# A change to a kernel

A Trainium2 kernel in raw Bass. Each change is traced through the code before it is run; then its result is given, and at the end why.

## The inputs

The reference program's inputs, by name, type and shape:

~~~text
L0_attn_x: float32 [8, 512, 128]
L0_attn_ln_g: float32 [128]
L0_attn_ln_b: float32 [128]
L0_attn_w_qkv: float32 [128, 384]
L0_attn_b_qkv: float32 [384]
L0_attn_w_rel: float32 [8, 16]
L0_attn_w_out: float32 [128, 128]
L0_attn_b_out: float32 [128]
L0_ffn_router_w: float32 [8, 128]
L0_ffn_W1: float32 [8, 128, 512]
L0_ffn_b1: float32 [8, 512]
L0_ffn_W2: float32 [8, 512, 128]
L0_ffn_b2: float32 [8, 128]
L1_attn_W_B: float32 [128, 128]
L1_attn_b_B: float32 [128]
L1_attn_W_C: float32 [128, 128]
L1_attn_b_C: float32 [128]
L1_attn_W_dt1: float32 [128, 32]
L1_attn_b_dt1: float32 [32]
L1_attn_W_dt2: float32 [32, 128]
L1_attn_b_dt2: float32 [128]
L1_attn_omega_base: float32 [128]
L1_attn_D: float32 [128]
L1_attn_W_out: float32 [128, 128]
L1_attn_b_out: float32 [128]
L1_ffn_gate_w: float32 [16, 128]
L1_ffn_w1: float32 [16, 128, 64]
L1_ffn_w2: float32 [16, 64, 128]
L1_ffn_w3: float32 [16, 128, 64]
L1_ffn_ws1: float32 [128, 128]
L1_ffn_ws2: float32 [128, 128]
L1_ffn_ws3: float32 [128, 128]
L2_attn_wq: float32 [128, 64]
L2_attn_bq: float32 [64]
L2_attn_wk: float32 [128, 64]
L2_attn_bk: float32 [64]
L2_attn_wv: float32 [128, 64]
L2_attn_bv: float32 [64]
L2_attn_wo: float32 [64, 128]
L2_attn_bo: float32 [128]
L2_ffn_Wg: float32 [128, 8]
L2_ffn_bg: float32 [8]
L2_ffn_W1: float32 [8, 128, 128]
L2_ffn_b1: float32 [8, 128]
L2_ffn_W2: float32 [8, 128, 128]
L2_ffn_b2: float32 [8, 128]
L3_attn_u: float32 [128, 16]
L3_attn_v: float32 [128, 16]
L3_attn_decay_logit: float32 [16]
L3_attn_alpha_logit: float32 [16]
L3_attn_k_base_gate_logit: float32 []
L3_attn_k_base_kernel: float32 [4]
L3_attn_proj_w: float32 [128, 128]
L3_attn_proj_b: float32 [128]
L3_attn_norm1_w: float32 [128]
L3_attn_norm2_w: float32 [128]
L3_attn_mlp_w1: float32 [128, 512]
L3_attn_mlp_b1: float32 [512]
L3_attn_mlp_w2: float32 [512, 128]
L3_attn_mlp_b2: float32 [128]
L3_ffn_wg: float32 [128, 8]
L3_ffn_W: float32 [8, 128, 128]
L3_ffn_b: float32 [8, 128]
~~~

## The kernel

This version passes the check below. Parts that the changes do not touch are left out, as marked.

~~~python
import numpy as np
import concourse.bass as bass
from concourse import mybir
from contextlib import ExitStack
FP = mybir.dt.float32
BF = mybir.dt.bfloat16
I32 = mybir.dt.int32
ACT = mybir.ActivationFunctionType
ALU = mybir.AluOpType
AX = mybir.AxisListType
B, S, D = 8, 512, 128
P = 128
# ... lines 13 to 15 left out
class Net:
    def __init__(self, nc, ctx):
# ... lines 18 to 22 left out
        self.ident = sb("ident", [P, P])
# ... lines 24 to 26 left out
class Scope:
# ... lines 28 to 30 left out
    def sb(self, name, shape, dt=FP):
        return self.ctx.enter_context(self.nc.sbuf_tensor(f"{self.tag}_{name}", shape, dt))
    def ps(self, name, shape=(P, 512), dt=FP):
        return self.ctx.enter_context(self.nc.psum_tensor(f"{self.tag}_{name}", list(shape), dt))
    def sem(self, name):
        handle = self.nc.alloc_semaphore(name=f"{self.tag}_{name}")
# ... lines 37 to 46 left out
def normalise_and_route(nc, net, tag, w, r, tables, kept, prefetch, fetched):
    with ExitStack() as ctx:
# ... lines 49 to 60 left out
        l_done, lT_done = p.sem("l_done"), p.sem("lT_done")
        g_done, lg_done = p.sem("g_done"), p.sem("lg_done")
        block = ctx.enter_context(nc.Block())
        n_loaded = 16
        def wait(eng, sem, n):
            if n > 0:
                eng.wait_ge(sem, n)
        def side_by_side(*stages):
            for c in range(-3, B):
                for f, k in stages:
                    if 0 <= c + k < B:
                        f(c + k)
        @block.sync
        def _(sp):
            sp.dma_start(wt[:, :], w).then_inc(loaded, 16)
            for dst, src in prefetch:
                sp.dma_start(dst, src).then_inc(fetched, 16)
            for c in range(B):
                sp.wait_ge(xn_done, c + 1)
                sp.dma_start(kept.rearrange("(t p) d -> p t d", p=P)[:, TC * c:TC * (c + 1), :],
                             xn[c][:, :, :]).then_inc(rows_kept, 16)
            sp.wait_ge(rows_kept, 16 * B)
        @block.gpsimd
        def _(pool):
            tables.fill(r, made)
        @block.vector
        def _(v):
            v.wait_ge(std_done, 1)
            nc.vector.reciprocal(net.rstd[:, :], std[:, :])
            v.drain()
            def norm(c):
                for k in range(TC):
                    t = TC * c + k
                    last = nc.vector.tensor_scalar(xn[c][:, k, :], net.x[:, t, :], net.stat[:, t, 0:1],
                                                   net.rstd[:, t:t + 1], ALU.subtract, ALU.mult)
                last.then_inc(xn_done, 1)
            def take_logits(c):
                v.wait_ge(g_done, c + 1)
                nc.vector.tensor_copy(lg[:, TC * c:TC * c + TC, :], gps[c % 2][:, :, :]).then_inc(lg_done, 1)
            side_by_side((norm, 3), (take_logits, 0))
            v.wait_ge(made, 1)
            v.drain()
            first_best(nc, v, r.lg, r.m, r.eq, r.idx, r.oh, r.iota, E)
            nc.vector.tensor_tensor(sh[:, :, :], r.lg[:, :, :], bcast(r.m[:, :], E), ALU.subtract).then_inc(shifted, 1)
            v.wait_ge(exped, 1)
            nc.vector.tensor_reduce(r.idx[:, :], sh[:, :, :], AX.X, ALU.add)
            v.drain()
            nc.vector.reciprocal(r.prob[:, :], r.idx[:, :])
        @block.tensor
        def _(pe):
            pe.wait_ge(loaded, n_loaded)
            def turn(c):
                pe.wait_ge(xn_done, c + 1)
                wait(pe, xT_done, c - 1)
                for k in range(TC):
                    last = nc.tensor.transpose(tps[c % 2][:, k * P:(k + 1) * P], xn[c][:, k, :], net.ident[:, :])
                last.then_inc(t_done, 1)
            def logits(c):
                pe.wait_ge(xT_done, c + 1)
                wait(pe, lT_done, c - 1)
                nc.tensor.matmul(lps[c % 2][0:E, :], wt[:, :], net.xT[:, c * S:(c + 1) * S],
                                 start=True, stop=True).then_inc(l_done, 1)
            def turn_logits(c):
                pe.wait_ge(lT_done, c + 1)
                wait(pe, lg_done, c - 1)
                for k in range(TC):
                    last = nc.tensor.transpose(gps[c % 2][:, k, :], lT[c % 2][:, k * P:(k + 1) * P], net.ident[0:E, 0:E])
                last.then_inc(g_done, 1)
            side_by_side((turn, 2), (logits, 1), (turn_logits, 0))
        @block.scalar
        def _(act):
            nc.scalar.activation(std[:, :], net.stat[:, :, 1], ACT.Sqrt, bias=net.epst[:, 0:1]).then_inc(std_done, 1)
            act.wait_ge(loaded, n_loaded)
            def copy_tokens(c):
                act.wait_ge(t_done, c + 1)
                nc.scalar.activation(net.xT[:, c * S:(c + 1) * S], tps[c % 2][:, :], ACT.Copy).then_inc(xT_done, 1)
            def copy_logits(c):
                act.wait_ge(l_done, c + 1)
                wait(act, g_done, c - 1)
                nc.scalar.activation(lT[c % 2][:, :], lps[c % 2][0:E, :], ACT.Copy).then_inc(lT_done, 1)
# ... lines 141 to 146 stand in the diff
    nc.vector.tensor_reduce(m[:, :], lg[:, :, :], AX.X, ALU.max)
    v.drain()
    nc.vector.tensor_tensor(eq[:, :, :], lg[:, :, :], bcast(m[:, :], E), ALU.is_equal)
    v.drain()
    nc.vector.scalar_tensor_tensor(eq[:, :, :], eq[:, :, :], float(-E), iota[:, :, :], ALU.mult, ALU.add)
    v.drain()
    nc.vector.tensor_reduce(idx[:, :], eq[:, :, :], AX.X, ALU.min)
    v.drain()
    return nc.vector.tensor_tensor(onehot[:, :, :], eq[:, :, :], bcast(idx[:, :], E), ALU.is_equal)
class Router:
    def __init__(self, nc, ctx, tag, E):
        p = Scope(nc, ctx, tag)
        self.E = E
        self.lg, self.eq, self.oh = p.sb("lg", [P, NT, E]), p.sb("eq", [P, NT, E]), p.sb("onehot", [P, NT, E])
        self.gate, self.iota = p.sb("gate", [P, NT, E]), p.sb("iota", [P, NT, E])
        self.m, self.idx, self.prob = p.sb("m", [P, NT]), p.sb("idx", [P, NT]), p.sb("prob", [P, NT])
def over_tiles(v, n):
    return v.unsqueeze(1).to_broadcast([v.shape[0], n, v.shape[1]])
class RouteTables:
    ROUNDS, K = 14, 4
    def __init__(self, nc, ctx, n_tiles):
        p = Scope(nc, ctx, "m0t")
        self.nc, self.n_tiles = nc, n_tiles
        self.tri, self.filled = p.sb("tri", [P, P]), p.sem("filled")
        self.step, self.tile, self.number = p.sb("step", [P, NT]), p.sb("tile", [P, n_tiles]), p.sb("number", [P, NT])
        self.slot, self.part = p.sb("slot", [P, P]), p.sb("part", [P, 1])
        self.digit, self.steps = p.sb("digit", [P, self.K]), p.sb("steps", [P, self.ROUNDS, self.K])
    def fill(self, r, made):
        pool, io = self.nc.gpsimd, dict(allow_small_or_imprecise_dtypes=True)
        pool.memset(self.tri[:, :], 1.0).then_inc(self.filled, 1)
        pool.iota(r.iota[:, :, :], pattern=[[0, NT], [1, r.E]], base=0, channel_multiplier=0, **io)
        pool.iota(self.step[:, :], pattern=[[P, NT]], base=0, channel_multiplier=0, **io)
        pool.iota(self.tile[:, :], pattern=[[1, self.n_tiles]], base=0, channel_multiplier=0, **io)
        pool.iota(self.slot[:, :], pattern=[[1, P]], base=0, channel_multiplier=0, **io)
        pool.iota(self.part[:, :], pattern=[[0, 1]], base=0, channel_multiplier=1, **io)
        pool.iota(self.number[:, :], pattern=[[1, NT]], base=0, channel_multiplier=0, **io)
        pool.iota(self.digit[:, :], pattern=[[1, self.K]], base=0, channel_multiplier=0, **io)
        for i in range(self.ROUNDS):
            pool.memset(self.steps[:, i, :], 0.5 / 4 ** i)
        pool.wait_ge(self.filled, 1)
        pool.affine_select(out=self.tri[:, :], in_=self.tri[:, :], compare_op=ALU.is_ge, fill=0.0,
                           base=-1, pattern=[[1, P]], channel_multiplier=-1).then_inc(made, 1)
def prefix_steps(nc, p, E, net, tri):
    tot, scan = p.sb("tot", [P, NT, E]), p.sb("scan", [P, NT, E])
    wps, tps = p.ps("wps", [P, NT, E]), p.ps("tps", [P, NT, E])
    mask_ready, counted = p.sem("mask_ready"), p.sem("counted")
    def on_tensor(pe, mask):
        pe.wait_ge(mask_ready, 1)
        flat = mask.rearrange("p t e -> p (t e)")
        nc.tensor.matmul(wps[:, :, :].rearrange("p t e -> p (t e)"), tri[:, :], flat, start=True, stop=True)
        nc.tensor.matmul(tps[:, :, :].rearrange("p t e -> p (t e)"), net.ones[:, :], flat,
                         start=True, stop=True).then_inc(counted, 1)
    def on_vector(v, loc, total=None):
        v.drain()
        v.sem_inc(mask_ready, 1)
        v.wait_ge(counted, 1)
        nc.vector.tensor_copy(tot[:, :, :], tps[:, :, :])
        v.drain()
        for e in range(E):
            nc.vector.tensor_tensor_scan(scan[:, :, e], net.ones[:, 0:NT], tot[:, :, e], 0.0, ALU.mult, ALU.add)
        v.drain()
        if total is not None:
            nc.vector.tensor_copy(total, scan[:, NT - 1, :])
            v.drain()
        nc.vector.tensor_tensor(scan[:, :, :], scan[:, :, :], tot[:, :, :], ALU.subtract)
        v.drain()
        nc.vector.tensor_tensor(loc, scan[:, :, :], wps[:, :, :], ALU.add)
        v.drain()
    return on_tensor, on_vector
def capacity_by_probability(nc, net, r, cap, tag, ahead, tables):
    E, TH = r.E, P // r.E
    rounds, K, digit = tables.ROUNDS, tables.K, tables.digit
    with ExitStack() as ctx:
        p = Scope(nc, ctx, tag + "_cap")
        key, cmp, loc = p.sb("key", [P, NT, E]), p.sb("cmp", [P, NT, E]), p.sb("loc", [P, NT, E])
        own, same = p.sb("own", [P, E]), p.sb("same", [P, TH, E])
        kT, gtT, eqT = p.sb("kT", [P, 2 * P]), p.sb("gtT", [P, 2 * P]), p.sb("eqT", [P, 2 * P])
        over = [p.sb(f"over{k}", [P, 2 * P]) for k in range(1, K)]
        jump, cand = p.sb("jump", [P, K]), p.sb("cand", [P, K])
        part, passed, t = p.sb("part", [P, K - 1]), p.sb("passed", [P, K - 1]), p.sb("t", [P, 1])
# ... lines 227 to 239 left out
        def _(sp):
# ... lines 241 to 244 left out
        def _(pe):
            pe.wait_ge(key_ready, 1)
            for h in range(2):
                last = nc.tensor.transpose(kps[:, h * P:(h + 1) * P], flat(key)[:, h * P:(h + 1) * P], net.ident[:, :])
# ... lines 249 to 255 left out
            for m, ps in ((gtT, gps), (eqT, eps)):
                for h in range(2):
                    last = nc.tensor.transpose(ps[:, h * P:(h + 1) * P], m[:, h * P:(h + 1) * P], net.ident[:, :])
# ... lines 259 to 261 left out
        def _(v):
# ... lines 263 to 265 left out
            nc.vector.tensor_reduce(own[:, :], net.ident[:, :].rearrange("p (t e) -> p e t", e=E), AX.X, ALU.add).then_inc(own_done, 1)
# ... lines 267 to 327 left out
def relative_attention(nc, net, d):
# ... lines 329 to 343 left out
    with ExitStack() as ctx:
# ... lines 345 to 410 left out
        before = mps_before()
# ... lines 412 to 442 left out
        def _(sp):
# ... lines 444 to 493 left out
        def _(pool):
# ... lines 495 to 524 left out
            nc.gpsimd.memset(net.ident[:, :], 0.0).then_inc(zeroed, 1)
            nc.gpsimd.memset(tiny[:, :], LN_EPS * LN_EPS).then_inc(zeroed, 1)
            pool.wait_ge(zeroed, 1)
            nc.gpsimd.affine_select(out=net.ident[:, :], in_=net.ident[:, :], compare_op=ALU.not_equal, fill=1.0,
# ... lines 529 to 561 left out
        def _(pe):
# ... lines 563 to 582 left out
            def turn_maxima(u):
                n = SLOTS * u + NS
                pe.wait_ge(a_used, NS * (u + 1))
                nc.tensor.transpose(aps[n % 3][0:NS, 0:P], nm[u % 2][:, :], net.ident[:, :]).then_inc(a_ready, 1)
# ... lines 587 to 602 left out
            def turn_outputs(u):
                pe.wait_ge(ot_copied, u + 1)
                claim("outputs", u)
                for q in range(TC):
                    last = nc.tensor.transpose(mps[:, q * P:(q + 1) * P], OT[u % 2][:, q * P:(q + 1) * P], net.ident[:, :])
                last.then_inc(ott_done, 1)
            def turn_sequence(b):
                pe.wait_ge(o_done, NG * (b + 1))
                claim("sequence", b)
                for q in range(TC):
                    last = nc.tensor.transpose(mps[:, q * P:(q + 1) * P], O[:, q, :], net.ident[:, :])
# ... lines 614 to 621 left out
            def turn_tokens(c, to):
                pe.wait_ge(xn_done, c + 1)
                for k in range(TC):
                    last = nc.tensor.transpose(to[:, k * P:(k + 1) * P], xn[c % 2][:, k, :], net.ident[:, :])
# ... lines 626 to 697 left out
        def _(act):
# ... lines 699 to 776 left out
        def _(v):
# ... lines 778 to 868 left out
def slots_by_expert(nc, net, gate, E, tables, expert_of, token, place):
# ... lines 870 to 872 left out
    with ExitStack() as ctx:
# ... lines 874 to 889 left out
        def _(pe):
# ... lines 891 to 899 left out
        def _(v):
# ... lines 901 to 949 left out
def tiles_by_expert(nc, net, N, expert_of, token, weights, F, fetched, n_fetched, xs, ys):
# ... lines 951 to 954 left out
    with ExitStack() as ctx:
# ... lines 956 to 959 left out
        xps, hps, yps = ([p.ps(f"{n}{i}") for i in range(2)] for n in ("xps", "hps", "yps"))
# ... lines 961 to 970 left out
        def _(sp):
# ... lines 972 to 977 left out
        def _(pool):
# ... lines 979 to 985 left out
        def _(pe):
            def turn(t):
                pe.wait_ge(x_loaded[t % NX], 16 * (t // NX + 1))
                wait(pe, xT_done, t - 1)
                nc.tensor.transpose(xps[t % 2][:, 0:P], x[t % NX][:, :], net.ident[:, :]).then_inc(x_turned, 1)
# ... lines 991 to 998 left out
            def down(t):
                wait(pe, y_done, t - 1)
                for f in range(nf):
                    pe.wait_ge(h_done, nf * t + f + 1)
                    last = nc.tensor.matmul(yps[t % 2][:, 0:D], hT[t % 2][:, f, :],
# ... lines 1004 to 1016 left out
        def _(act):
# ... lines 1018 to 1026 left out
        def _(v):
# ... lines 1028 to 1036 left out
            def output(t):
# ... lines 1038 to 1040 left out
                nc.vector.tensor_tensor(y[t % NB][:, :], yps[t % 2][:, 0:D], ws[t % 3][:, B2:B2 + D], ALU.add).then_inc(y_done, 1)
# ... lines 1042 to 1076 left out
class MemoryWeights:
    def __init__(self, nc, ctx, d):
# ... lines 1079 to 1081 left out
        E, _, I = f("w1").shape
# ... lines 1083 to 1101 left out
def memory_and_swiglu(nc, net, d, mw, place, ys):
# ... lines 1103 to 1105 left out
    E, _, I = f("w1").shape
    GROUPS, KEEP, TOP = 4, 2, 4
# ... lines 1108 to 1114 left out
    with ExitStack() as ctx:
# ... lines 1116 to 1138 left out
        yps, ops, bps, cps = p.ps("yps", [P, TC, D]), p.ps("ops"), p.ps("bps"), p.ps("cps")
# ... lines 1140 to 1145 left out
        W1_turned, W1T_done, W12_ready, W12_done = (p.sem(n) for n in ("W1_turned", "W1T_done", "W12_ready", "W12_done"))
# ... lines 1147 to 1157 left out
        here = lambda c: 0 <= c < B
# ... lines 1159 to 1164 left out
        def _(sp):
# ... lines 1166 to 1176 left out
        def _(pool):
# ... lines 1178 to 1206 left out
            nc.gpsimd.tensor_scalar(Dg[:, :], net.ident[:, :], Dc[:, :], None, ALU.mult).then_inc(diag, 1)
            fetch_back(0)
            for s in steps:
                for j in range(NW):
                    if here(s):
                        inner_units(s, j)
                if here(s + 6):
                    first_normal(s + 6)
                if 1 <= s + 9 < B:
                    fetch_back(s + 9)
        @block.tensor
        def _(pe):
            def up(c, j):
                u = NW * c + j
                if j == 0:
                    pe.wait_ge(xT2_done, min(c + 2, B))
                    pe.wait_ge(z_read, min(c + 5, B))
                    pe.wait_ge(shifted, min(c + 2, B))
                wait(pe, a_done, u - 1)
                nc.tensor.matmul(up_a[u % 2][:, :], w1[:, expert(j), :], net.xT[:, c * S:(c + 1) * S], start=True, stop=True)
                wait(pe, t_done, u - 1)
                nc.tensor.matmul(up_b[u % 2][:, :], w3[:, expert(j), :], net.xT[:, c * S:(c + 1) * S],
                                 start=True, stop=True).then_inc(up_done, 1)
            def down(c, k):
                if k == 0:
                    pe.wait_ge(h_done, NW * (c + 1))
                    wait(pe, y_added, c)
                for j in range(NW):
                    last = nc.tensor.matmul(yps[:, k, :], h[c % 2][:, j, k * P:(k + 1) * P], w2[:, expert(j), :],
                                            start=(j == 0), stop=(j == NW - 1))
                if k == TC - 1:
                    last.then_inc(y_done, 1)
            def outer(c):
                pe.wait_ge(r_done, c + 1)
                wait(pe, o_added, c)
                wait(pe, gT_done, c - 1)
                for q in range(TC):
                    tok = slice(q * P, (q + 1) * P)
                    nc.tensor.matmul(ops[:, tok], r[c % 2][:, tok], Wo[:, :], start=True, stop=False)
                    last = nc.tensor.matmul(ops[:, tok], net.xT[:, c * S + q * P:c * S + (q + 1) * P], Dg[:, :],
                                            start=False, stop=True)
                last.then_inc(o_done, 1)
            def turn_gates(c):
                pe.wait_ge(gate_done, c + 1)
                pe.wait_ge(o_added, min(c + 2, B))
                for k in range(TC):
                    last = nc.tensor.transpose(ops[0:E, k * P:(k + 1) * P], gate[:, TC * c + k, :], net.ident[:, :])
                last.then_inc(turned, 1)
            def turn_first(c):
                pe.wait_ge(xn1_done, c + 1)
                wait(pe, xT1_done, c)
                for k in range(TC):
                    last = nc.tensor.transpose(up_a[0][:, k * P:(k + 1) * P], xn1[c % 2][:, k, :], net.ident[:, :])
                last.then_inc(x1_turned, 1)
            def turn_second(c):
                pe.wait_ge(xn2_done, c + 1)
                wait(pe, xT2_done, c)
                for k in range(TC):
                    last = nc.tensor.transpose(up_a[1][:, k * P:(k + 1) * P], xn2[c % 2][:, k, :], net.ident[:, :])
                last.then_inc(x2_turned, 1)
            def steps_of_time(c):
                pe.wait_ge(xT1_done, c + 1)
                wait(pe, z_read, c)
                if c == 0:
                    pe.wait_ge(W12_done, 2)
                nc.tensor.matmul(up_b[0][:, :], W12[:, :], net.xT[:, c * S:(c + 1) * S], start=True, stop=True).then_inc(z_ready, 1)
            def join_tables():
                nc.tensor.transpose(yps[0:T1, 0, :], W1[:, :], net.ident[:, :]).then_inc(W1_turned, 1)
                pe.wait_ge(W1T_done, 1)
                nc.tensor.matmul(yps[:, 1, :], W1T[:, :], W2[:, :], start=True, stop=True)
                nc.tensor.matmul(yps[:, 2, 0:8], W2[:, :], b1[:, :].to_broadcast([T1, 8]), start=True, stop=True).then_inc(W12_ready, 1)
            def logits(c):
                pe.wait_ge(xT2_done, c + 1)
                wait(pe, shifted, c)
                for k in range(TC):
                    last = nc.tensor.matmul(up_b[1][:, k * E:(k + 1) * E], net.xT[:, c * S + k * P:c * S + (k + 1) * P],
                                            gw[:, :], start=True, stop=True)
                last.then_inc(lg_ready, 1)
            def input_gates(c):
                wait(pe, r_done, c)
                nc.tensor.matmul(bps[:, :], WB[:, :], net.xT[:, c * S:(c + 1) * S], start=True, stop=True)
# ... lines 1288 to 1293 stand in the diff
                        up(s, j)
                    if s >= 0 and here(s + 1) and j == MID:
# ... lines 1296 to 1301 stand in the diff
                    pe.wait_ge(t_done, NW * (s + 1))
                if s < 0 and here(s + 5):
                    steps_of_time(s + 5)
                if s >= 0 and here(s + 2):
                    turn_second(s + 2)
                if s >= 0 and here(s + 5):
                    steps_of_time(s + 5)
                if s >= 0 and here(s + 4):
                    input_gates(s + 4)
                if s >= 0 and here(s + 3):
                    outer(s + 3)
                if s < 0 and here(s + 2):
                    turn_second(s + 2)
                if here(s + 2):
                    logits(s + 2)
# ... lines 1317 to 1322 stand in the diff
                if here(s):
                    for k in range(TC):
                        down(s, k)
        @block.scalar
        def _(act):
            def silu(c, j):
                u = NW * c + j
                act.wait_ge(up_done, u + 1)
                wait(act, h_done, u - 2)
                nc.scalar.activation(sl[u % 3][:, :], up_a[u % 2][:, :], ACT.Silu).then_inc(a_done, 1)
            def keep_gates(c):
                act.wait_ge(turned, c + 1)
                wait(act, kept[c % 2], 16 * (c // 2))
                nc.scalar.activation(gT[c % 2][:, :], ops[0:E, :], ACT.Copy).then_inc(gT_done, 1)
            def second_normal(c):
                act.wait_ge(rstd2_done, c + 1)
                wait(act, x2_turned, c - 1)
                for k in range(TC):
                    tile = TC * c + k
                    last = nc.scalar.activation(xn2[c % 2][:, k, :], net.x[:, tile, :], ACT.Identity,
                                                scale=rstd2[:, tile:tile + 1], bias=moved[:, tile:tile + 1])
                last.then_inc(xn2_done, 1)
            def copy_first(c):
                act.wait_ge(x1_turned, c + 1)
                nc.scalar.activation(net.xT[:, c * S:(c + 1) * S], up_a[0][:, :], ACT.Copy).then_inc(xT1_done, 1)
            def copy_second(c):
                act.wait_ge(x2_turned, c + 1)
                nc.scalar.activation(net.xT[:, c * S:(c + 1) * S], up_a[1][:, :], ACT.Copy).then_inc(xT2_done, 1)
            def softplus_parts(c):
                act.wait_ge(z_ready, c + 1)
                wait(act, phi_done, c - 1)
                nc.scalar.activation(rz[c % 2][:, :], up_b[0][:, :], ACT.Relu, bias=b12[:, :])
                act.drain()
                nc.scalar.activation(az[:, :], up_b[0][:, :], ACT.Abs, bias=b12[:, :]).then_inc(z_read, 1)
            def softplus_exp(c):
                act.drain()
                nc.scalar.activation(az[:, :], az[:, :], ACT.Exp, scale=-1.0)
            def gate_exponentials(c):
                act.wait_ge(shifted, c + 1)
                nc.scalar.activation(scores[c % 2][:, :, :], scores[c % 2][:, :, :], ACT.Exp).then_inc(exped, 1)
            def softplus_log(c):
                act.drain()
                nc.scalar.activation(l[c % 2][:, :], az[:, :], ACT.Ln, bias=1.0).then_inc(sp_done, 1)
            def trig(c):
                act.wait_ge(phi_done, c + 1)
                wait(act, r_done, c - 1)
                nc.scalar.activation(sn[c % 2][:, :], ph[:, :], ACT.Sin)
                nc.scalar.activation(cn[c % 2][:, :], ph[:, :], ACT.Abs)
                act.drain()
                nc.scalar.activation(cn[c % 2][:, :], cn[c % 2][:, :], ACT.Sin, bias=half_pi[:, :], scale=-1.0).then_inc(trig_done, 1)
            def first_root(c):
                act.wait_ge(stat0_done, c + 1)
                tiles = slice(TC * c, TC * (c + 1))
                nc.scalar.activation(std[:, tiles], net.stat[:, tiles, 1], ACT.Sqrt, bias=net.epst[:, 0:1]).then_inc(std1_done, 1)
            def second_root(c):
                act.wait_ge(stat_done, c + 1)
                tiles = slice(TC * c, TC * (c + 1))
                nc.scalar.activation(std2[:, tiles], net.stat[:, tiles, 1], ACT.Sqrt, bias=net.epst[:, 0:1]).then_inc(std2_done, 1)
            act.wait_ge(consts, 1)
            act.wait_ge(W1_turned, 1)
            nc.scalar.activation(W1T[:, :], yps[0:T1, 0, :], ACT.Copy).then_inc(W1T_done, 1)
            act.wait_ge(W12_ready, 1)
            nc.scalar.activation(W12[:, :], yps[:, 1, :], ACT.Copy).then_inc(W12_done, 1)
            nc.scalar.activation(b12[:, :], yps[:, 2, 0:1], ACT.Identity, bias=b2[:, :]).then_inc(W12_done, 1)
            act.wait_ge(W12_done, 2)
            for s in steps:
                for j in range(NW):
                    if here(s):
                        silu(s, j)
                    if s >= 0 and here(s + 1) and j == MID:
                        keep_gates(s + 1)
                if here(s + 5):
                    copy_first(s + 5)
                if here(s + 2):
                    second_normal(s + 2)
                if here(s + 5):
                    softplus_parts(s + 5)
                if here(s + 2):
                    copy_second(s + 2)
                if here(s + 5):
# ... lines 1403 to 1418 left out
        def _(v):
# ... lines 1420 to 1504 left out
            def add_output(c):
                v.wait_ge(y_done, c + 1)
                xt = net.x[:, TC * c:TC * (c + 1), :]
                tt(xt, xt, yps[:, :, :], ALU.add).then_inc(y_added, 1)
# ... lines 1509 to 1578 left out
def causal_and_gelu(nc, net, d):
# ... lines 1580 to 1582 left out
    SPLACE = ((1, 0), (2, 0), (1, P), (0, 0))
    PROB = (0, P, 3 * P, 6 * P)
    TPLACE = ((0, 0), (1, 0), (2, 0), (1, 3 * P))
    ORDER = (1, 0, 2, 3)
    with ExitStack() as ctx:
# ... lines 1588 to 1606 left out
        tps, ups, yps = p.ps("tps"), p.ps("ups"), p.ps("yps", [P, TC, D])
# ... lines 1608 to 1628 left out
        def here(c):
            return 0 <= c < B
# ... lines 1631 to 1639 left out
        def _(sp):
# ... lines 1641 to 1677 left out
        def _(pool):
# ... lines 1679 to 1708 left out
        def _(pe):
            def turn_first(c):
                pe.wait_ge(xn1_done, c + 1)
                wait_for(pe, xT_done, c - 2)
                for k in range(TC):
                    last = nc.tensor.transpose(tps[:, tok(k)], xn1[c % 2][:, k, :], net.ident[:, :])
# ... lines 1715 to 1718 left out
            def join_tables():
                pe.wait_ge(v_loaded, 16)
                nc.tensor.transpose(ups[0:H, 0:P], wv[:, :], net.ident[:, :]).then_inc(wv_turned, 1)
# ... lines 1722 to 1731 left out
            def scores(c):
# ... lines 1733 to 1735 left out
                for q in ORDER:
                    bank, off = SPLACE[q]
                    n = (q + 1) * P
                    nc.tensor.matmul(sps[bank][:, off:off + n], qk[c % 2][0:H, q * P:n], kT[c % 2][:, 0:n],
                                     start=True, stop=True).then_inc(s_ready, 1)
            def turn_prob(c):
                pe.wait_ge(p_done, c + 1)
                for k in range(TC):
                    bank, off = TPLACE[k]
                    for q in range(k, TC):
                        last = nc.tensor.transpose(sps[bank][:, off + (q - k) * P:off + (q - k + 1) * P],
                                                   prob[c % 2][:, PROB[q] + k * P:PROB[q] + (k + 1) * P], net.ident[:, :])
# ... lines 1748 to 1757 left out
            def turn_second(c):
                pe.wait_ge(xn2_done, c + 1)
                wait_for(pe, qk_done, c + 1)
                for k in range(TC):
                    last = nc.tensor.transpose(tps[:, tok(k)], xn2[c % 2][:, k, :], net.ident[:, :])
# ... lines 1763 to 1769 left out
            def turn_choice(c):
                pe.wait_ge(oh_done, c + 1)
                for k in range(TC):
                    last = nc.tensor.transpose(ups[0:E, tok(k)], oh[c % 2][:, k, :], net.ident[:, :])
# ... lines 1774 to 1781 left out
            def down(c, k):
# ... lines 1783 to 1787 left out
                nc.tensor.matmul(yps[:, k, :], ohT[c % 2][:, tok(k)], b2[:, :], start=True, stop=False)
                for e in range(E):
                    last = nc.tensor.matmul(yps[:, k, :], h[c % 2][:, e, tok(k)], W2[:, e, :], start=False, stop=(e == E - 1))
# ... lines 1791 to 1849 left out
        def _(act):
# ... lines 1851 to 1880 left out
            def exponentials(c):
# ... lines 1882 to 1884 left out
                for q in ORDER:
                    bank, off = SPLACE[q]
                    n = (q + 1) * P
                    last = nc.scalar.activation(prob[c % 2][:, PROB[q]:PROB[q] + n], sps[bank][:, off:off + n], ACT.Exp,
# ... lines 1889 to 1926 left out
        def _(v):
# ... lines 1928 to 1935 left out
            def maxima(c):
                wait_for(v, p_done, c - 2)
                for i, q in enumerate(ORDER):
                    bank, off = SPLACE[q]
                    v.wait_ge(s_ready, TC * c + (1, 3, 3, 4)[i])
                    dg = sps[bank][:, off + q * P:off + (q + 1) * P]
                    tt(dg, dg, mask[:, :], ALU.add)
                v.drain()
                for q in ORDER:
                    bank, off = SPLACE[q]
                    last = nc.vector.tensor_reduce(nb[c % 2][:, q:q + 1], sps[bank][:, off:off + (q + 1) * P], AX.X, ALU.max,
                                                   negate=True)
                last.then_inc(nb_done, 1)
            def copy_prob(c):
                v.wait_ge(p_turned, c + 1)
                wait_for(v, o_ready, c - 2)
                for k in range(TC):
                    bank, off = TPLACE[k]
                    last = nc.vector.tensor_copy(PT[k][c % 2][:, :], sps[bank][:, off:off + (TC - k) * P])
# ... lines 1955 to 1994 left out
            def add_output(c):
                v.wait_ge(y_done, c + 1)
                xt = net.x[:, tiles(c), :]
                tt(xt, xt, yps[:, :, :], ALU.add).then_inc(y_added, 1)
# ... lines 1999 to 2052 left out
def decay_mlp_and_linear(nc, net, d, out):
# ... lines 2054 to 2062 left out
    GROUPS = ((0, (B - 2) * TC), ((B - 2) * TC, NT))
    assert QR <= ST
    with ExitStack() as ctx:
# ... lines 2066 to 2094 left out
        small, aps, yps = p.ps("small"), p.ps("aps"), p.ps("yps", [P, TC, D])
# ... lines 2096 to 2125 left out
        def here(c):
            return 0 <= c < B
# ... lines 2128 to 2135 left out
        def _(sp):
# ... lines 2137 to 2161 left out
        def _(pool):
# ... lines 2163 to 2234 left out
        def _(pe):
            def turn_first(c):
                pe.wait_ge(hn_done, c + 1)
                wait_for(pe, xT_done, c - 4)
                for k in range(TC):
                    last = nc.tensor.transpose(tps[:, tok(k)], hn[c % 3][:, k, :], net.ident[:, :])
                last.then_inc(h_turned, 1)
            def project_wide(c):
# ... lines 2243 to 2245 left out
                for k in range(TC):
                    bank = aps if k < 2 else qps
                    last = nc.tensor.matmul(bank[:, W * (k % 2):W * (k % 2 + 1)], hT[c % 2][:, tok(k)], wide[:, :],
# ... lines 2249 to 2251 left out
            def turn_factors(c):
# ... lines 2253 to 2255 left out
                for k in range(TC):
                    nc.tensor.transpose(qps[0:QR + R, tok(k)], Q5[c % 2][:, k, :, :].rearrange("p b r -> p (b r)"),
                                        net.ident[:, :])
                wait_for(pe, h2_done, c - 1)
                for k in range(TC):
                    last = nc.tensor.transpose(kps[0:QR, tok(k)], K5[c % 2][:, k, 0:NB, :].rearrange("p b r -> p (b r)"),
                                               net.ident[:, :])
# ... lines 2263 to 2287 left out
            def turn_second(c):
                pe.wait_ge(xn2_done, c + 1)
                wait_for(pe, QT_done, c + 1)
                for k in range(TC):
                    last = nc.tensor.transpose(qps[:, tok(k)], xn2[c % 2][:, k, :], net.ident[:, :])
# ... lines 2293 to 2300 left out
            def down(c, k):
# ... lines 2302 to 2304 left out
                for f in range(NF):
                    last = nc.tensor.matmul(yps[:, k, :], hb[c % 2][:, f, tok(k)], w2[:, f, :],
# ... lines 2307 to 2309 left out
            def turn_third(c):
                pe.wait_ge(xn3_done, c + 1)
                wait_for(pe, hT_done, c + 3)
                for k in range(TC):
                    last = nc.tensor.transpose(tps[:, tok(k)], xn3[c % 2][:, k, :], net.ident[:, :])
                last.then_inc(x3_turned, 1)
            def logits(c):
                pe.wait_ge(xT_done, c + 1)
                wait_for(pe, SS_done, c + 2)
                bank = small if c < B - 1 else tps
                for k in range(TC):
                    last = nc.tensor.matmul(bank[:, E * k:E * (k + 1)], net.xT[:, c * S + k * P:c * S + (k + 1) * P], wr[:, :],
                                            start=True, stop=True)
                last.then_inc(lg_done, 1)
            def count(g):
                pe.wait_ge(oh_done, g + 1)
                bank, n = (aps, tps)[g], (GROUPS[g][1] - GROUPS[g][0]) * E
                chosen = oh[:, GROUPS[g][0]:GROUPS[g][1], :].rearrange("p t e -> p (t e)")
                nc.tensor.matmul(bank[:, 0:n], tri[:, :], chosen, start=True, stop=True)
                nc.tensor.matmul(bank[:, n:2 * n], net.ones[:, :], chosen, start=True, stop=True).then_inc(counted_in, 1)
            def turn_gates(c):
# ... lines 2331 to 2337 left out
                nc.tensor.transpose((yps[:, 0, :] if c else tps)[0:TC * E, 0:P], gates[:, tiles(c), :].rearrange("p a b -> p (a b)"),
                                    net.ident[:, :]).then_inc(gates_turned, 1)
            def add_bias(c):
                pe.wait_ge(gT_done, c + 1)
                nc.tensor.matmul(yps[:, :, :].rearrange("p a b -> p (a b)") if c else tps[:, :], gT[c % 2][:, :],
                                 bd[:, :, :].rearrange("p a b -> p (a b)"), start=True, stop=True).then_inc(bias_ready, 1)
            def products(t):
# ... lines 2345 to 2353 left out
                for q, bank, done in ((1, high_bank, high_ready), (0, low_bank, low_ready)):
                    if t >= 3:
                        pe.wait_ge((low_added, scaled)[q], t - 2)
                    nc.tensor.matmul(bank[t % 3][:, :], net.xT[:, t * P:(t + 1) * P],
# ... lines 2358 to 2415 left out
        def _(act):
# ... lines 2417 to 2445 left out
            def copy_wide(c):
# ... lines 2447 to 2449 left out
                for q, bank in enumerate((aps, qps)):
                    act.wait_ge(hq_ready, 2 * c + q + 1)
                    nc.scalar.activation(hq[c % 2][:, 2 * q:2 * q + 2, :].rearrange("p a b -> p (a b)"), bank[:, 0:2 * W],
# ... lines 2453 to 2468 left out
            def keep_gates(c):
# ... lines 2470 to 2472 left out
                nc.scalar.activation(gT[c % 2][:, :], (yps[:, 0, :] if c else tps)[0:TC * E, 0:P], ACT.Copy).then_inc(gT_done, 1)
# ... lines 2474 to 2536 left out
        def _(v):
# ... lines 2538 to 2601 left out
            def add_output(c):
# ... lines 2603 to 2605 left out
                tt(xt, xt, yps[:, :, :], ALU.add).then_inc(x_added, 1)
# ... lines 2607 to 2641 left out
            def locate(g):
                a, b = GROUPS[g]
                part, bank, n = slice(a, b), (aps, tps)[g], (b - a) * E
                v.wait_ge(counted_in, g + 1)
                nc.vector.tensor_copy(flat(tot[:, part, :]), bank[:, n:2 * n])
# ... lines 2647 to 2654 left out
                tt(flat(loc[:, part, :]), flat(loc[:, part, :]), bank[:, 0:n], ALU.add).then_inc(scanned, 1)
# ... lines 2656 to 2667 left out
            def add_linear_bias(c):
                v.wait_ge(bias_ready, c + 1)
                xt = flat(net.x[:, tiles(c), :])
                tt(xt, xt, flat(yps[:, :, :]) if c else tps[:, :], ALU.add).then_inc(bias_added, 1)
# ... lines 2672 to 2696 left out
            ts(G0[:, :], net.ident[:, :], ker[:, 0:1], None, ALU.mult)
            ts(G1[:, :], net.ident[:, 0:K - 1], 0.0, None, ALU.mult)
            for t in range(1, K):
                v.drain()
                stt(G0[:, t:P], net.ident[:, 0:P - t], ker[:, t:t + 1], G0[:, t:P], ALU.mult, ALU.add)
                stt(G1[:, 0:t], net.ident[:, P - t:P], ker[:, t:t + 1], G1[:, 0:t], ALU.mult, ALU.add)
# ... lines 2703 to 2756 left out
        net = Net(nc, ctx)
# ... lines 2758 to 2820 left out
~~~

## The check

Each version is built for the chip and then run in the instruction-level simulator with its race detector on. The run must end, and the outputs must be finite and agree with the reference within bounds. A version can fail by a data race, a semaphore race, a deadlock, NaN or inf, wrong values, a read of memory that it has not written, or a refusal by the build. The simulator fills memory that was never written with NaN and refuses most reads of bytes that still belong to an earlier tile.

## Change 1, to the kernel above

~~~diff
--- before.py
+++ after.py
@@ -141,6 +141,9 @@
             side_by_side((copy_tokens, 2), (copy_logits, 1))
             act.wait_ge(shifted, 1)
             nc.scalar.activation(sh[:, :, :], sh[:, :, :], ACT.Exp).then_inc(exped, 1)
+def keep_busy(nc, net, bank, n):
+    for _ in range(n):
+        nc.tensor.matmul(bank, net.ident[:, :], net.ident[:, :], start=True, stop=True)
 def bcast(ap, n):
     return ap.unsqueeze(len(ap.shape)).to_broadcast(list(ap.shape) + [n])
 def first_best(nc, v, lg, m, eq, idx, onehot, iota, E):
@@ -1288,6 +1291,8 @@
                 nc.tensor.matmul(cps[:, :], WC[:, :], net.xT[:, c * S:(c + 1) * S], start=True, stop=True).then_inc(bc_ready, 1)
             join_tables()
             pe.wait_ge(diag, 1)
+            pe.wait_ge(W12_done, 2)
+            keep_busy(nc, net, yps[:, 3, :], 50)
             for s in steps:
                 for j in range(NW):
                     if here(s):
@@ -1296,6 +1301,8 @@
                         turn_gates(s + 1)
                 if here(s):
                     pe.wait_ge(a_done, NW * (s + 1))
+                if s < 0 and here(s + 5):
+                    keep_busy(nc, net, yps[:, 3, :], 10)
                 if here(s + 5):
                     turn_first(s + 5)
                 if here(s):
@@ -1317,6 +1324,7 @@
                 if s < 0 and here(s + 1):
                     turn_gates(s + 1)
                 if s < 0 and here(s + 4):
+                    keep_busy(nc, net, yps[:, 3, :], 8)
                     input_gates(s + 4)
                 if s < 0 and here(s + 3):
                     outer(s + 3)
~~~

### Trace

1. The hunks in order.
   - Hunk 1 defines `keep_busy(nc, net, bank, n)` at module level: `n` matmuls with `net.ident` as both operands, `start=True, stop=True`, into `bank`, with no semaphore.
   - Hunk 2, in the tensor block of `memory_and_swiglu`, adds `pe.wait_ge(W12_done, 2)` and 50 matmuls into `yps[:, 3, :]` after `join_tables()` and the `diag` wait.
   - Hunk 3 adds 10 such matmuls before `turn_first(s + 5)` when `s < 0 and here(s + 5)`.
   - Hunk 4 adds 8 before `input_gates(s + 4)` when `s < 0 and here(s + 4)`.

2. Hunk 1, operands. `self.ident = sb("ident", [P, P])` uses the same dtype for both operands, 128 partitions by 128 columns. The output is `yps[:, 3, :]` of `p.ps("yps", [P, TC, D])`, fp32 in PSUM by the default `dt=FP`. `copy_first` copies all 512 columns of `up_a[0]`, filled by `k * P` blocks, into S = 512 columns, so TC = 4 and index 3 is legal. Bytes 1536 to 2047 of a 2 KiB bank are written: 128 columns, within one bank. TensorE reads SBUF and writes PSUM, as the Trainium skill's PSUM page allows. Names `nc` and `net` are parameters of the enclosing function, and the helper is at module level before any call runs.

3. Is `net.ident` written before the read? `relative_attention` zeroes it with `memset`, waits `zeroed`, and fills the diagonal by `affine_select`. In this function `join_tables` already uses it as the transpose identity before the new matmuls, and Pool only reads it, in `tensor_scalar(Dg[:, :], net.ident[:, :], ...)`, with the `diag` increment awaited by PE as well. No printed line rewrites it here. These two readers of `net.ident`, which lies in SBUF, do not conflict.

4. Hunk 2, bank conflict. ScalarE reads the yps bank three times: `W1T` from slot 0, `W12` from slot 1, `b12` from slot 2. A PE write in slot 3 during any of these would collide, since the Trainium skill's PSUM page guards by bank and quadrant, not by column. Does the wait cover all three? The W1T copy increments `W1T_done`, which PE awaits inside `join_tables`. The other two each do `.then_inc(W12_done, 1)` on completion, so the value goes 0, 1, 2, and 2 is reached only when both reads are over. The new wait closes it; without it the 50 matmuls would have met those reads.

5. Can that wait hang? ScalarE's path is `consts`, `W1_turned`, `W12_ready`, two activations, then its own `wait_ge(W12_done, 2)`. Both PE increments come from `join_tables`, issued before the new wait. In the old order PE met the same wait in `steps_of_time(0)`, at s = -5. Between the two places lie turns such as `turn_first(0)`, whose ScalarE consumer `copy_first(0)` sits after ScalarE's own W12_done wait, so nothing before 2 depends on them. There are exactly two increments and no lower threshold, so no semaphore ambiguity arises.

6. Hunk 3 by hand. s = -5 gives c = 0: 10 matmuls, then `turn_first(0)`. s = -3 gives c = 2; s = -1 gives c = 4, the last. s = 0 adds none. Who else touches yps then? `down(s, k)` runs under `here(s)`, so first at s = 0. `add_output(c)` on VectorE waits `y_done >= c + 1`, which only `down` increments; its first read therefore follows `down(0, 3)`. In the whole s < 0 range PE is the only user of the bank after W12_done.

7. Hunk 4: s = -4 to -1, c = 0 to 3, 8 matmuls each. The same range argument holds, and `input_gates` writes `bps` and `cps`, other banks. `outer` has a two-matmul group in `ops`, also another bank; `keep_busy` does not stand inside that loop.

8. Do the start flags destroy a sum? `first_mm` clears bits over the whole yps bank. An open group there exists only in `down`, where each k runs j = 0 to NW-1 without interruption by `keep_busy`. The last new matmul comes at s = -1, before `down(0, 0)`, whose j = 0 matmul starts afresh and overwrites. Slot 3 is rewritten by `down(0, 3)` with start at j = 0, so identity values do not reach `add_output`.

9. Is write after write unguarded? `keep_busy` repeats into one slot, then `down` writes it, all on TensorE full-array tiles. The PSUM page states that matmuls start and complete in program order, so those writes land in issue order. The later `y_done` from `last` of `down(0, 3)` therefore also covers the older writes for VectorE.

10. Weighing: no fault survives. The riskiest new access is the 50-matmul burst into a bank ScalarE has just been reading, closed by `pe.wait_ge(W12_done, 2)`; later bursts are closed by `s < 0` against `down` and `y_done`. The added work only delays PE, and every cross-engine order still rests on semaphores. The forecast is that the version passes.

Verdict before the run: it passes the check (chance of passing: 96 in 100).

### Result

The version passed the check. It also gave the right result on a Trainium2 chip.

## Why change 1 passed

A near version failed with a data race:

~~~text
PsumBankConflict: PSUM bank conflict (core 0): Activation READ(p1_yps) and the earlier PE WRITE(p1_yps) both use PSUM bank 4, partitions 0-31, and nothing orders them: the earlier instruction is PE instruction #2342 and engine Activation is only synchronized with PE instructions through #2333.
Prior Instruction I-10975 :  PE Matmult out=[dt.float32@p1_yps_set+384:[[512, 128], [1, 128]]] in=[dt.float32@ident_set:[[128, 128], [1, 128]], dt.float32@ident_set:[[128, 128], [1, 128]]] start_tensor_calc=True stop_tensor_calc=True tile_size=(128, 128) tile_position=(0, 0) 
[cut]
~~~

From that version to this one:

~~~diff
--- before.py
+++ after.py
@@ -1292,4 +1292,5 @@
             join_tables()
             pe.wait_ge(diag, 1)
+            pe.wait_ge(W12_done, 2)
             keep_busy(nc, net, yps[:, 3, :], 50)
             for s in steps:
~~~

The place most likely to break is the first burst, `keep_busy(nc, net, yps[:, 3, :], 50)`. Just before it, `join_tables` leaves slots 1 and 2 of the same bank for ScalarE, which reads `yps[:, 1, :]` into `W12` and `yps[:, 2, 0:1]` into `b12`. The burst writes slot 3: other columns, but the same bank and partitions. The deciding rule is on the Trainium skill's PSUM page: two engines must be ordered by bank and quadrant, not by address.

`pe.wait_ge(W12_done, 2)` supplies the order. Each of the two ScalarE instructions adds 1 on completion, so the value 2 means both reads are over. The third reader, into `W1T`, is already awaited through `W1T_done` inside `join_tables`.

The near version lacks exactly this line. Its message reports a PE write to `p1_yps_set+384`, with both inputs `ident_set`. Offset 384 is slot 3 (3 × 128), so the writer is a `keep_busy` matmul. The Activation read is not named; it is likely one of the two above. PE #2342 lies past #2333, the last PE instruction that Activation had synchronized with.

The later bursts run only for `s < 0`, after that wait. `down(0, k)` first comes at s = 0, and the printed `add_output` waits for `y_done`.

The trace in hindsight. Step 4 decided it: three reads of the bank, one closed by `W1T_done` and two by the new wait. The near run bears out its remark on the missing wait, though the message does not name the exact read. Recounted: bytes 1536 to 2047 match offset 384 in fp32; hunk 3 covers c = 0 to 4 and hunk 4 covers c = 0 to 3.

Step 6 says PE is the only user of the bank for `s < 0`; that rested partly on left-out VectorE and ScalarE lines and on the unprinted `steps`. The pass shows no conflict there in the simulator. The wait of step 5 did not hang, and the separate chip run gave the right result.

To carry over. When filler matmuls are added into a spare slice of a PSUM tensor, list every other engine's reads and writes of that whole bank, not only of the slice, and check that the PE waits for the last of those that come before the fillers to complete, and that the later ones wait for the PE.
